# A change to a kernel

A Trainium2 kernel in Tile for eight cores. Each change is traced through the code before it is run; then its result is given, and at the end why.

## The inputs

From the reference program:

~~~python
kernel_name = 'mk_xattn_seq_d2_seqx_r2_630cf9'
~~~

The reference program's inputs, by name, type and shape, before any split over the cores:

~~~text
x: bfloat16 [32, 224, 512]
ctx_512: bfloat16 [32, 750, 256]
L0_xattn_Wq: bfloat16 [512, 512]
L0_xattn_bq: bfloat16 [512]
L0_xattn_Wk: bfloat16 [256, 512]
L0_xattn_bk: bfloat16 [512]
L0_xattn_Wv: bfloat16 [256, 512]
L0_xattn_bv: bfloat16 [512]
L0_xattn_gamma: bfloat16 [512]
L0_xattn_beta: bfloat16 [512]
L1_xattn_Wq: bfloat16 [512, 512]
L1_xattn_bq: bfloat16 [512]
L1_xattn_Wk: bfloat16 [256, 512]
L1_xattn_bk: bfloat16 [512]
L1_xattn_Wv: bfloat16 [256, 512]
L1_xattn_bv: bfloat16 [512]
L1_xattn_gamma: bfloat16 [512]
L1_xattn_beta: bfloat16 [512]
~~~

## The kernel

This version passes the check below.

~~~python
import math
import concourse.bass as bass
from concourse import mybir
from concourse.libnrt import (
    PhysicalAddress,
    get_dma_mask_from_physical,
    logical_to_physical_core_id,
)
from concourse.masks import make_identity
AF = mybir.ActivationFunctionType
ALU = mybir.AluOpType
BF = mybir.dt.bfloat16
F32 = mybir.dt.float32
PSUM = bass.MemoryType.PSUM
NB = 4
T = 224
TH = 112
M = 750
MP = 125
NJ = 6
E = 512
LS = 32
L = 256
EC = 320
SCALE = 1.0 / math.sqrt(E)
EPS = 1e-6
def input_shard_spec():
    b = (("core_a", "core_b", "hbm"), None, None)
    return {"x": b, "ctx_512": b, "L1_xattn_Wk": (("core_a", "core_b", "hbm"), None)}
def kernel(tc, ins, outs):
    nc = tc.nc
    out = outs[0]
    nc.scalar.preload_act_table_set("natural_log_exp_and_others")
    with (
        tc.tile_pool(name="const", bufs=1) as cp,
        tc.tile_pool(name="work", bufs=2) as wp,
        tc.tile_pool(name="ps", bufs=1, space=PSUM) as pp,
    ):
        wq, wk, wv, bkc, gb, bb = {}, {}, {}, {}, {}, {}
        W = {(l, n): ins[f"L{l}_xattn_{n}"][:] for l in (0, 1) for n in ("Wq", "Wk", "Wv", "bk", "bv", "gamma", "beta")}
        for l in (0, 1):
            wq[l] = cp.tile([128, 4, E], BF, name=f"wq{l}")
            wk[l] = cp.tile([128, 2, E] if l == 0 else [LS, E], BF, name=f"wk{l}")
            wv[l] = cp.tile([128, 2, E], BF, name=f"wv{l}")
            bkc[l] = cp.tile([128, 4] if l else [4, 128], BF, name=f"bkc{l}")
            gb[l] = cp.tile([TH, E], BF, name=f"gb{l}")
            bb[l] = cp.tile([TH, E], BF, name=f"bb{l}")
        gcol = cp.tile([128, 4], BF, name="gcol")
        xn = cp.tile([113, 2 * NB, E], BF, name="xn")
        yn = cp.tile([113, 2 * NB, E], BF, name="yn")
        cn = cp.tile([MP, NB, NJ, L], BF, name="cn")
        def load_w(l):
            nc.sync.dma_start(out=wk[l][:], in_=W[l, "Wk"].rearrange("(k p) e -> p k e", p=128) if l == 0 else W[l, "Wk"])
            wqr = W[l, "Wq"].rearrange("(k p) e -> p k e", p=128)
            bkr = W[l, "bk"].rearrange("(k p) -> p k", p=128) if l else W[l, "bk"].rearrange("(k p) -> k p", p=128)
            nc.sync.dma_start(out=bkc[l][:], in_=bkr)
            nc.sync.dma_start(out=wq[l][:, 0:2, :], in_=wqr[:, 0:2, :])
            nc.sync.dma_start(out=wq[l][:, 2:4, :], in_=wqr[:, 2:4, :])
        def load_x(b):
            nc.sync.dma_start(out=xn[0:TH, 2 * b:2 * b + 2, :], in_=ins["x"][b].rearrange("(h p) e -> p h e", p=TH))
        def load_c(b):
            nc.sync.dma_start(out=cn[:, b], in_=ins["ctx_512"][b].rearrange("(j p) l -> p j l", p=MP))
        with tc.manual_schedule(engines={mybir.EngineType.PE, mybir.EngineType.Activation, mybir.EngineType.DVE, mybir.EngineType.Pool}):
            wz = cp.tile([128, 512], BF, name="wz")
            nc.vector.memset(wz[:], 0.0)
            wps = pp.tile([128, 512], F32, name="tr", bufs=1)
            for _ in range(7):
                nc.tensor.matmul(wps[:], wz[:, 0:128], wz[:], start=True, stop=True)
            load_x(0)
            load_w(0)
            load_c(0)
            load_x(1)
            load_c(1)
            nc.sync.dma_start(out=wv[0][:], in_=W[0, "Wv"].rearrange("(k p) e -> p k e", p=128))
            nc.gpsimd.dma_start(out=xn[TH:113, :, :], in_=W[0, "bv"].unsqueeze(0).unsqueeze(0).to_broadcast([1, 2 * NB, E]))
            nc.gpsimd.dma_start(out=yn[TH:113, :, :], in_=W[1, "bv"].unsqueeze(0).unsqueeze(0).to_broadcast([1, 2 * NB, E]))
            nc.gpsimd.dma_start(out=gcol[:], in_=W[0, "gamma"].rearrange("(k p) -> p k", p=128))
            load_x(2)
            load_c(2)
            load_w(1)
            load_x(3)
            load_c(3)
            for l in (0, 1):
                if l == 1:
                    nc.sync.dma_start(out=wv[1][:], in_=W[1, "Wv"].rearrange("(k p) e -> p k e", p=128))
                nc.sync.dma_start(out=gb[l][:], in_=W[l, "gamma"].unsqueeze(0).to_broadcast([TH, E]))
                nc.sync.dma_start(out=bb[l][:], in_=W[l, "beta"].unsqueeze(0).to_broadcast([TH, E]))
            idn = cp.tile([128, 128], BF, name="idn")
            make_identity(nc, idn[:])
            ipat = cp.tile([113, 2, TH], BF, name="ipat")
            for h in range(2):
                nc.vector.tensor_copy(ipat[:, h, :], idn[0:113, 0:TH])
            ipat_fix = ipat
            epsc = cp.tile([128, 1], F32, name="epsc")
            nc.vector.memset(epsc[:], EPS)
            rz = [cp.tile([MP, NJ, 32], BF, name=f"rz{i}") for i in range(2)]
            rzw = cp.tile([MP, NJ, 113], BF, name="rzw")
            sel = cp.tile([128, 2, 113], BF, name="sel")
            for t in rz + [sel]:
                nc.vector.memset(t[:], 0.0)
            for h in range(2):
                nc.vector.memset(sel[64 * h:64 * h + 64, h, TH:113], 1.0)
            nc.gpsimd.memset(rzw[:], 0.0)
            ctxT = cp.tile([128, NB, 2, NJ, 128], BF, name="ctxT")
            xT = [cp.tile([128, 4, NB * T], BF, name=f"xT{l}") for l in (0, 1)]
            def tpose(dst, src, on_act):
                if on_act:
                    nc.scalar.activation(dst, src, AF.Copy)
                else:
                    nc.vector.tensor_copy(dst, src)
            A0 = cp.tile([128, 4, L + 2], BF, name="A0")
            a1own = cp.tile([128, 4, LS], BF, name="a1own")
            a1s = cp.tile([128, 4, 2], BF, name="a1s")
            a1all = cp.tile([128, 4, L], BF, name="a1all")
            wT = {}
            banks = {"lg": 2, "qk": 1, "sp": 1, "pc": 1, "pr": 2, "tr": 1}
            def w_tk():
                wqT = cp.tile([128, 4, 4, 128], BF, name="wqT1")
                wkT = cp.tile([128, 4, LS + 1], BF, name="wkT1")
                wT[1] = (wqT, wkT)
                tk = pp.tile([128, 4, LS], BF, name="tr", bufs=1)
                for ft in range(4):
                    nc.tensor.transpose(tk[:, ft, :], wk[1][:, ft * 128:ft * 128 + 128], idn[0:LS, 0:LS])
                def ev():
                    nc.vector.tensor_copy(wkT[:, :, 0:LS], tk[:])
                    nc.vector.tensor_copy(wkT[:, :, LS], bkc[1][:])
                return ev
            def w_tq(q, on_act):
                wqT = wT[1][0]
                tq = pp.tile([128, 2, 4, 128], BF, name="tr", bufs=1)
                for i in range(2):
                    for ft in range(4):
                        et = 2 * q + i
                        nc.tensor.transpose(tq[:, i, ft, :], wq[1][:, et, ft * 128:ft * 128 + 128], idn[:])
                return lambda: tpose(wqT[:, 2 * q:2 * q + 2], tq[:], on_act)
            def w_a(et, bank):
                wqT, wkT = wT[0]
                ap = pp.tile([128, 512], F32, name=bank, bufs=banks[bank])
                for ft in range(4):
                    nc.tensor.matmul(ap[:, 0:L + 1], wqT[:, et, ft, :], wkT[:, ft, :], start=(ft == 0), stop=(ft == 3))
                def ev():
                    if et % 2:
                        nc.vector.tensor_copy(A0[:, et, 0:L + 1], ap[:, 0:L + 1])
                    else:
                        nc.scalar.activation(A0[:, et, 0:L + 1], ap[:, 0:L + 1], AF.Copy)
                return ev
            def w_a1(cc):
                wqT, wkT = wT[1]
                ap = pp.tile([128, 4, 64], F32, name="tr", bufs=1)
                for et in range(4):
                    for ft in range(4):
                        nc.tensor.matmul(ap[:, et, 0:LS + 1], wqT[:, et, ft, :], wkT[:, ft, :],
                                         start=(ft == 0), stop=(ft == 3))
                def ev():
                    g = gcol[:].unsqueeze(2)
                    nc.vector.tensor_tensor(a1own[:], ap[:, :, 0:LS], g.to_broadcast([128, 4, LS]), op=ALU.mult)
                    nc.vector.tensor_tensor(a1s[:, :, 0:1], ap[:, :, LS:LS + 1], g, op=ALU.mult)
                    n = cc.remote_dma_broadcast_einops(a1all[:].rearrange("p t (r l) -> p t r l", r=8), a1own[:],
                                                       remote_sem=cc.sems[len(legs)], repeat="R p t l -> S p t R l")
                    cc.wait_inc(cc.sems[len(legs)], n, acquire=[a1all[:]])
                return ev
            def a_lhs(l, et, lt):
                if l == 0:
                    return A0[:, et, lt * 128:lt * 128 + 128]
                return a1all[:, et, lt * 128:lt * 128 + 128]
            def a_col(l, et):
                return (A0[:, et, L:L + 1] if l == 0 else a1s[:, et, 0:1]).to_broadcast([128, 128])
            def prep_x(b, bank="tr", on_act=False):
                t = pp.tile([128, 4, 2, TH], BF, name=bank, bufs=banks[bank])
                for h in range(2):
                    for et in range(4):
                        nc.tensor.transpose(t[:, et, h, :], xn[0:TH, 2 * b + h, et * 128:et * 128 + 128], idn[0:TH, 0:TH])
                return lambda: tpose(xT[0][:, :, b * T:b * T + T], t[:].rearrange("p e h t -> p e (h t)"), on_act)
            def prep_c(b, lt, on_act, bank="tr"):
                t = pp.tile([128, 8, 128], BF, name=bank, bufs=banks[bank])
                for j in range(NJ):
                    nc.tensor.transpose(t[:, j, 0:MP], cn[:, b, j, lt * 128:lt * 128 + 128], idn[0:MP, 0:MP])
                return lambda: tpose(ctxT[:, b, lt, :, 0:MP], t[:, 0:NJ, 0:MP], on_act)
            class Step:
                def __init__(self, l, b):
                    self.l, self.b = l, b
                def q(self):
                    l, b = self.l, self.b
                    qk = pp.tile([128, 2, T], F32, name="qk", bufs=1)
                    for lt in range(2):
                        for et in range(4):
                            nc.tensor.matmul(qk[:, lt, :], a_lhs(l, et, lt),
                                             xT[l][:, et, b * T:b * T + T], start=(et == 0), stop=(et == 3))
                    sp = pp.tile([128, 512], F32, name="sp", bufs=1)
                    for et in range(4):
                        nc.tensor.matmul(sp[:, 0:T], a_col(l, et), xT[l][:, et, b * T:b * T + T],
                                         start=(et == 0), stop=(et == 3))
                    self.qk_t, self.s_t = qk, sp
                def qev(self):
                    qk = self.qk_t
                    self.qkT = wp.tile([128, 2, T], BF, name="qkT")
                    nc.scalar.activation(self.qkT[:], qk[:], AF.Copy)
                    self.lo = wp.tile([MP, NJ, T], F32, name="lo")
                    self.nm = wp.tile([MP, NJ], F32, name="nm")
                    self.zs = wp.tile([MP, NJ], F32, name="zs")
                    self.P = wp.tile([MP, NJ, T], BF, name="P")
                    self.lg = {}
                def sev(self):
                    self.sb = wp.tile([128, T], F32, name="sb")
                    nc.scalar.activation(self.sb[:], self.s_t[:, 0:T], AF.Copy)
                def logits(self, jp, i0=None):
                    if i0 != 1:
                        self.lg[jp] = pp.tile([MP, 2, 256], F32, name="lg", bufs=2)
                    lg = self.lg[jp]
                    for i in range(2) if i0 is None else (i0,):
                        j = 2 * jp + i
                        for lt in range(2):
                            nc.tensor.matmul(lg[:, i, 0:T], ctxT[:, self.b, lt, j, 0:MP], self.qkT[:, lt, :],
                                             start=(lt == 0), stop=(lt == 1))
                def ttr(self, j):
                    nc.vector.tensor_tensor_reduce(self.lo[:, j, :], self.lg[j // 2][:, j % 2, 0:T], self.sb[0:MP, :],
                                                   -SCALE, 3.0e38, op0=ALU.add, op1=ALU.min,
                                                   accum_out=self.nm[:, j:j + 1])
                def ex(self, j):
                    nc.scalar.activation(self.P[:, j, :], self.lo[:, j, :], AF.Exp, bias=self.nm[:, j:j + 1], scale=-1.0,
                                         accum_out=self.zs[:, j:j + 1])
                def rc(self, j0, j1):
                    if j0 == 0:
                        self.r = wp.tile([MP, NJ], F32, name="r")
                        self.rz = rz[self.b % 2]
                        self.cs_t = wp.tile([MP, NJ, L], BF, name="cs")
                    nc.vector.reciprocal(self.r[:, j0:j1], self.zs[:, j0:j1])
                def rzc(self, wide=False):
                    nc.vector.tensor_copy(rzw[:, :, TH] if wide else self.rz[:, :, 0], self.r[:])
                def cs(self, j, eng=nc.vector):
                    if eng is nc.scalar:
                        nc.scalar.activation(self.cs_t[:, j, :], cn[:, self.b, j, :], AF.Copy, scale=self.r[:, j:j + 1])
                        return
                    eng.tensor_scalar(self.cs_t[:, j, :], cn[:, self.b, j, :], self.r[:, j:j + 1], None, op0=ALU.mult)
                def p1(self):
                    self.p1_t = pp.tile([128, 512], F32, name="sp", bufs=1)
                    for i in range(3):
                        for g in range(4):
                            j, h = g % 2 * 3 + i, g // 2
                            nc.tensor.matmul(self.p1_t[32 * g:32 * g + 32, 0:TH], self.rz[:, j, :],
                                             self.P[:, j, h * TH:h * TH + TH], start=(i == 0), stop=(i == 2),
                                             tile_position=(0, 32 * g))
                def p1e(self):
                    self.pq = wp.tile([128, TH], BF, name="pq")
                    nc.vector.tensor_copy(self.pq[:], self.p1_t[:, 0:TH])
                def p1z(self):
                    for h in range(2):
                        nc.tensor.matmul(self.p1_t[0:113, 256 + h * TH:256 + h * TH + TH], sel[:, h, :], self.pq[:],
                                         start=True, stop=True)
                def lmev(self):
                    self.lm = wp.tile([113, 2, TH], BF, name="lm")
                    nc.vector.tensor_tensor(self.lm[:].rearrange("p h t -> p (h t)"), self.p1_t[0:113, 256:256 + T],
                                            ipat[:].rearrange("p h t -> p (h t)"), op=ALU.add)
                def p1h(self, t0, t1):
                    self.p1_t = pp.tile([128, 512], F32, name="sp" if t0 == 0 else "tr", bufs=1)
                    for j in range(NJ):
                        nc.tensor.matmul(self.p1_t[0:113, t0:t1], rzw[:, j, :], self.P[:, j, t0:t1],
                                         start=(j == 0), stop=False)
                    nc.tensor.matmul(self.p1_t[0:113, t0:t1], idn[0:TH, 0:113], idn[0:TH, 0:TH],
                                     start=False, stop=True)
                def lmevh(self, t0, t1):
                    if t0 == 0:
                        self.lm = wp.tile([113, 2, TH], BF, name="lm")
                    nc.scalar.activation(self.lm[:].rearrange("p h t -> p (h t)")[:, t0:t1], self.p1_t[0:113, t0:t1], AF.Copy)
                def pc(self, lt, js, t0=0, t1=T, last=None):
                    if not hasattr(self, "pc_t"):
                        self.pc_t = pp.tile([128, 2, T], F32, name="pc" if t0 == 0 else "qk", bufs=1)
                    if not hasattr(self, "pcT"):
                        self.pcT = wp.tile([128, 2, T], BF, name="pcT")
                    full = t1 - t0 == T
                    for j in js:
                        first = j == js[0] if not full else (lt == 0 and j == 2)
                        end = j == (last if full else js[-1])
                        nc.tensor.matmul(self.pc_t[:, lt, t0:t1], self.cs_t[:, j, lt * 128:lt * 128 + 128],
                                         self.P[:, j, t0:t1], start=first, stop=end)
                def pcev(self, t0=0, t1=T):
                    nc.scalar.activation(self.pcT[:, :, t0:t1], self.pc_t[:, :, t0:t1], AF.Copy)
                def pr(self, h):
                    l, b = self.l, self.b
                    res = xn if l == 0 else yn
                    if h == 0:
                        self.st = wp.tile([TH, 2, 6], F32, name="st")
                        self.mv = wp.tile([TH, 2, 2], F32, name="mv")
                        self.rs_t = wp.tile([TH, 2], F32, name="rs")
                        self.nmr = wp.tile([TH, 2], F32, name="nmr")
                        self.n = wp.tile([TH, 2, E], BF, name="n")
                        self.prs = {}
                    pr = self.prs[h] = pp.tile([TH, E], F32, name="pr", bufs=2)
                    nc.tensor.matmul(pr[:], self.lm[:, h, :], res[:, 2 * b + h, :], start=True, stop=False)
                    for lt in range(2):
                        nc.tensor.matmul(pr[:], self.pcT[:, lt, h * TH:h * TH + TH], wv[l][:, lt, :],
                                         start=False, stop=(lt == 1))
                def bn(self, h, part=0):
                    if part != 2:
                        nc.vector.bn_stats(self.st[:, h, :], self.prs[h][:])
                    if part != 1:
                        nc.vector.bn_aggr(self.mv[:, h, :], self.st[:, h, :])
                def rs(self, h0=0, h1=2):
                    rs, mv = self.rs_t[:, h0:h1], self.mv[:, h0:h1]
                    nc.scalar.activation(rs, mv[:, :, 1], AF.Ln, bias=epsc[0:TH, :])
                    nc.scalar.activation(rs, rs, AF.Exp, scale=-0.5)
                def nmrc(self, h0=0, h1=2):
                    nc.vector.scalar_tensor_tensor(self.nmr[:, h0:h1], self.mv[:, h0:h1, 0], -1.0,
                                                   self.rs_t[:, h0:h1], op0=ALU.mult, op1=ALU.mult)
                def final1(self, h, one=False):
                    self.t = wp.tile([TH, E], BF, name="g")
                    for e in (slice(0, E),) if one else (slice(0, E // 2), slice(E // 2, E)):
                        nc.vector.scalar_tensor_tensor(self.t[:, e], self.prs[h][:, e], self.mv[:, h, 0:1],
                                                       gb[1][:, e], op0=ALU.subtract, op1=ALU.mult)
                def final2(self, h, e0, e1):
                    nc.vector.scalar_tensor_tensor(fin[self.b, h][:, e0:e1], self.t[:, e0:e1], self.rs_t[:, h:h + 1],
                                                   bb[1][:, e0:e1], op0=ALU.mult, op1=ALU.add)
                def norm(self, h):
                    nc.scalar.activation(self.n[:, h, :], self.prs[h][:], AF.Identity, bias=self.nmr[:, h:h + 1],
                                         scale=self.rs_t[:, h:h + 1])
                def ntr(self, on_act):
                    t = pp.tile([128, 4, 2, TH], BF, name="tr", bufs=1)
                    for h in range(2):
                        for et in range(4):
                            nc.tensor.transpose(t[:, et, h, :], self.n[:, h, et * 128:et * 128 + 128], idn[0:TH, 0:TH])
                    return lambda: tpose(xT[1][:, :, self.b * T:self.b * T + T],
                                         t[:].rearrange("p e h t -> p e (h t)"), on_act)
                def affine(self, h, eng, part=0, e0=0, e1=E):
                    if part != 2:
                        if e0 == 0:
                            self.g = wp.tile([TH, E], BF, name="g")
                        eng.tensor_tensor(self.g[:, e0:e1], self.n[:, h, e0:e1], gb[self.l][:, e0:e1], op=ALU.mult)
                    if part != 1:
                        dst = yn[0:TH, 2 * self.b + h, e0:e1] if self.l == 0 else fin[self.b, h][:, e0:e1]
                        eng.tensor_tensor(dst, self.g[:, e0:e1], bb[self.l][:, e0:e1], op=ALU.add)
            HE = E // 2
            halves = [[(h, 0, HE), (h, HE, E)] for h in range(2)]
            whole = [[(h, 0, E)] for h in range(2)]
            pieces = {0: whole, 1: halves, 2: halves, 3: [whole[0], halves[1]]}
            keys = [(b, p) for b in range(NB) for ps in pieces[b] for p in ps]
            cuts = {(b, p): [(e, e + HE) for e in range(p[1], p[2], HE)] for b, p in keys}
            legs = [(key, c) for key in keys for c in cuts[key]]
            recv = {(key, c): cp.tile([TH, 8, c[1] - c[0]], BF, name=f"recv{key[0]}_{key[1][0]}_{c[0]}")
                    for key, c in legs}
            fin = {(b, h): cp.tile([TH, E], BF, name=f"fin{b}_{h}") for b in range(NB) for h in range(2)}
            def send(cc, b, pc):
                key = (b, pc)
                h, e0, e1 = pc
                src_t = fin[b, h][:, e0:e1]
                done = cc.sems[len(legs) + 1]
                for arm in tc.SwitchCoreId([mybir.EngineType.Pool, mybir.EngineType.SP], n=128):
                    me = arm.logical % 8
                    base = arm.logical - me
                    root = logical_to_physical_core_id(base, arm.node_id_4)
                    if me:
                        pa = PhysicalAddress.from_phys(root, node_id=arm.node_id_4)
                        mask = get_dma_mask_from_physical(arm.pa.phys, root)
                        for c in cuts[key]:
                            cc.remote_dma(recv[key, c][:, me], fin[b, h][:, c[0]:c[1]],
                                          remote_sem=cc.sems[legs.index((key, c))], pid=pa.pnc, routing_id=pa.rid,
                                          dma_engine_mask=mask, local_sem=done)
                        if key == keys[-1]:
                            cc.wait_inc(done, len(legs) * bin(mask).count("1"),
                                        acquire_for_writing=[t[:] for t in fin.values()], block_collective=True)
                    else:
                        if key == keys[0]:
                            cc.wait_entry_barrier(synchronizes=[t[:] for t in recv.values()])
                        n_inc = 0
                        for k in range(1, 8):
                            src = logical_to_physical_core_id(base + k, arm.node_id_4)
                            n_inc += bin(get_dma_mask_from_physical(src, root)).count("1")
                        ov = out[:].rearrange("(r b) (h p) e -> p r b h e", b=NB, p=TH)
                        nc.sync.dma_start(out=ov[:, 0, b, h, e0:e1], in_=fin[b, h][:, e0:e1])
                        for c in cuts[key]:
                            rv = recv[key, c]
                            cc.wait_inc(cc.sems[legs.index((key, c))], n_inc, acquire=[rv[:]])
                            nc.sync.dma_start(out=ov[:, 1:8, b, h, c[0]:c[1]], in_=rv[:, 1:8])
            S = [Step(0, b) for b in range(NB)] + [Step(1, b) for b in range(NB)]
            wqT0 = cp.tile([128, 4, 4, 128], BF, name="wqT0")
            wkT0 = cp.tile([128, 4, L + 1], BF, name="wkT0")
            wT[0] = (wqT0, wkT0)
            prep_x(0, "pc")()
            tk = [pp.tile([128, 2 * L + 4], BF, name=n, bufs=banks[n]) for n in ("tr", "sp")]
            for ft in range(4):
                for lt in range(2):
                    nc.tensor.transpose(tk[ft // 2][:, ft % 2 * L + lt * 128:ft % 2 * L + lt * 128 + 128],
                                        wk[0][:, lt, ft * 128:ft * 128 + 128], idn[:])
            nc.tensor.transpose(tk[1][:, 2 * L:2 * L + 4], bkc[0][:], idn[0:4, 0:4])
            nc.scalar.activation(wkT0[:, 0:2, 0:L], tk[0][:, 0:2 * L].rearrange("p (k l) -> p k l", k=2), AF.Copy)
            nc.vector.tensor_copy(wkT0[:, 2:4, 0:L], tk[1][:, 0:2 * L].rearrange("p (k l) -> p k l", k=2))
            nc.vector.tensor_copy(wkT0[:, :, L], tk[1][:, 2 * L:2 * L + 4])
            def w_tq0(et):
                tq = pp.tile([128, 4, 128], BF, name=("pr", "pr", "lg", "lg")[et], bufs=2)
                for ft in range(4):
                    nc.tensor.transpose(tq[:, ft, :], wq[0][:, et, ft * 128:ft * 128 + 128], idn[:])
                if et % 2:
                    nc.scalar.activation(wqT0[:, et], tq[:], AF.Copy)
                else:
                    nc.vector.tensor_copy(wqT0[:, et], tq[:])
            w_tq0(0)
            w_tq0(1)
            w_tq0(2)
            ea = [w_a(0, "qk")]
            w_tq0(3)
            ea.append(w_a(1, "pc"))
            ea.pop(0)()
            ea.append(w_a(2, "sp"))
            ea.pop(0)()
            ea.append(w_a(3, "lg"))
            ea.pop(0)()
            ev = [prep_c(0, 0, False, "pr"), prep_c(0, 1, True, "pr")]
            ea.pop(0)()
            S[0].q()
            for e in ev:
                e()
            S[0].qev()
            S[0].sev()
            fill = {
                0: "x1 c10 c11 x2 c20 c21",
                1: "tk tq0 tq1 x3",
                2: "a c30 c31 n0",
                3: "- - n1",
                4: "- - n2",
                5: "- - n3",
            }
            def filler(w, k):
                bank = "pr" if k == 0 else "tr"
                if w[0] == "x":
                    return prep_x(int(w[1]), on_act=True)
                if w[0] == "c":
                    return prep_c(int(w[1]), int(w[2]), w == "c20", bank)
                if w[0] == "n":
                    return S[int(w[1])].ntr(k == 2)
                if w == "tk":
                    return w_tk()
                if w[:2] == "tq":
                    return w_tq(int(w[2]), False)
                return w_a1(cc)
            with tc.collective(replica_groups=[list(range(8))], shared_outs=[t[:] for t in recv.values()] + [a1all[:]],
                               sems=len(legs) + 2) as cc:
                pend = []
                late = lambda: None
                for k in range(8):
                    nx = S[k]
                    pv = S[k - 1] if k >= 1 else None
                    qq = S[k + 1] if k + 1 < 8 else None
                    fl = fill.get(k, "").split()
                    def fpe():
                        w = fl.pop(0) if fl else "-"
                        if w != "-":
                            for u in w.split(","):
                                pend.append(filler(u, k))
                    def fev():
                        while pend:
                            pend.pop(0)()
                    if not pv:
                        fpe()
                    nx.logits(0, 0)
                    if pv:
                        pv.p1z()
                        pv.lmev()
                    nx.logits(0, 1)
                    nx.logits(1)
                    fev()
                    for j in range(4):
                        nx.ttr(j)
                        nx.ex(j)
                    if pv:
                        pv.pr(0)
                        pv.bn(0, 1)
                    nx.rc(0, 2)
                    if pv:
                        pv.bn(0, 2)
                        if k == 7:
                            pv.rs(0, 1)
                    if k == 6:
                        nx.cs(1, nc.scalar)
                    if k >= 6:
                        late()
                    if k < 7:
                        nx.cs(0, nc.gpsimd)
                    if k < 6:
                        nx.cs(1, nc.gpsimd)
                        late()
                    late = lambda: None
                    fpe()
                    nx.logits(2)
                    fev()
                    nx.ttr(4)
                    nx.ttr(5)
                    if k == 7:
                        nx.rc(2, 4)
                        pv.nmrc(0, 1)
                    nx.ex(4)
                    if k == 7:
                        pv.norm(0)
                    nx.ex(5)
                    if k == 7:
                        nx.cs(0, nc.scalar)
                        h0, h1 = (0, TH), (TH, T)
                        js = (1, 2, 3, 4, 0, 5)
                        pv.pr(1)
                        for j in range(1, 4):
                            nx.cs(j)
                        nx.rc(4, 5)
                        nx.cs(4)
                        pv.affine(0, nc.vector, 0, 0, HE)
                        pv.affine(0, nc.gpsimd, 1, HE, E)
                        send(cc, pv.b, pieces[pv.b][0][0])
                        pv.affine(0, nc.gpsimd, 2, HE, E)
                        send(cc, pv.b, pieces[pv.b][0][1])
                        nx.rc(5, 6)
                        nx.cs(5)
                        nx.rzc(True)
                        pv.bn(1)
                        warm = pp.tile([128, 512], F32, name="tr", bufs=1)
                        for _ in range(6):
                            nc.tensor.matmul(warm[:], wz[:, 0:128], wz[:], start=True, stop=True)
                        for lt in range(2):
                            nx.pc(lt, js, *h0)
                        nx.pcev(*h0)
                        nx.p1h(*h0)
                        nx.lmevh(*h0)
                        pv.rs(1, 2)
                        pv.final1(1, True)
                        for p in pieces[pv.b][1]:
                            pv.final2(*p)
                            send(cc, pv.b, p)
                        del nx.pc_t
                        nx.pc(0, js, *h1)
                        nx.pr(0)
                        nx.pc(1, js, *h1)
                        nx.pcev(*h1)
                        nx.p1h(*h1)
                        nx.lmevh(*h1)
                        nx.pr(1)
                        nx.bn(0)
                        nx.rs(0, 1)
                        nx.final1(0, True)
                        nx.final2(0, 0, E)
                        send(cc, NB - 1, pieces[NB - 1][0][0])
                        nx.bn(1)
                        nx.rs(1, 2)
                        nx.final1(1)
                        for p in pieces[NB - 1][1]:
                            nx.final2(*p)
                            send(cc, NB - 1, p)
                        break
                    nx.rc(2, 4)
                    split = pv and pv.l == 1
                    if pv:
                        pv.pr(1)
                    fpe()
                    if k < 3:
                        nx.cs(2)
                        nx.cs(3)
                        fev()
                        if pv:
                            pv.bn(1)
                    else:
                        pv.bn(1, 1)
                        nx.cs(2)
                        nx.cs(3)
                    if qq:
                        qq.q()
                        qq.qev()
                    fpe()
                    nx.rc(4, 6)
                    if k >= 3:
                        pv.bn(1, 2)
                    nx.cs(4)
                    nx.cs(5)
                    nx.rzc()
                    if pv:
                        pv.rs()
                        pv.nmrc()
                    if qq:
                        qq.sev()
                    fev()
                    ja, jb = ((2, 3, 1), (4, 5, 0)) if k == 6 else ((2, 3, 0, 1), (4, 5))
                    nx.pc(0, ja)
                    nx.pc(1, ja)
                    nx.p1()
                    nx.p1e()
                    nx.pc(0, jb)
                    nx.pc(1, jb, last=jb[-1])
                    if pv:
                        pv.norm(0)
                        if k == 6:
                            pv.norm(1)
                        nx.pcev()
                        if k < 6:
                            pv.norm(1)
                        if split:
                            ec = EC if k < 6 else E
                            if ec < E:
                                pv.affine(0, nc.vector, 0, 0, ec)
                                pv.affine(0, nc.gpsimd, 0, ec, E)
                                send(cc, pv.b, pieces[pv.b][0][0])
                            else:
                                pv.affine(0, nc.vector, 1)
                                for p in pieces[pv.b][0]:
                                    pv.affine(0, nc.vector, 2, p[1], p[2])
                                    send(cc, pv.b, p)
                    else:
                        nx.pcev()
                    fpe()
                    if k < 3:
                        fev()
                    if not pv:
                        fpe()
                        fev()
                    assert not fl
                    if pv and pv.l == 1:
                        pv.affine(1, nc.gpsimd, 1, *pieces[pv.b][1][0][1:])
                        def late(pv=pv):
                            for p in pieces[pv.b][1]:
                                if p[1]:
                                    pv.affine(1, nc.gpsimd, 1, *p[1:])
                                pv.affine(1, nc.gpsimd, 2, *p[1:])
                                send(cc, pv.b, p)
                    elif pv:
                        pv.affine(0, nc.gpsimd)
                        def late(pv=pv):
                            pv.affine(1, nc.gpsimd)
~~~

## The check

Each version is built for the chip and then run in the instruction-level simulator with its race detector on. The run must end, and the outputs must be finite and agree with the reference within bounds. A version can fail by a data race, a semaphore race, a deadlock, NaN or inf, wrong values, a read of memory that it has not written, or a refusal by the build. The simulator fills memory that was never written with NaN and refuses most reads of bytes that still belong to an earlier tile. Tile gives a tile its slot at its first write; tiles of one tag take their slots in the order in which the code first writes them, while other ready work may be reordered; a deadlock over slots is found when the kernel is built.

## Change 1, to the kernel above

~~~diff
--- before.py
+++ after.py
@@ -307,9 +307,9 @@
                     for e in (slice(0, E),) if one else (slice(0, E // 2), slice(E // 2, E)):
                         nc.vector.scalar_tensor_tensor(self.t[:, e], self.prs[h][:, e], self.mv[:, h, 0:1],
                                                        gb[1][:, e], op0=ALU.subtract, op1=ALU.mult)
-                def final2(self, h, e0, e1):
-                    nc.vector.scalar_tensor_tensor(fin[self.b, h][:, e0:e1], self.t[:, e0:e1], self.rs_t[:, h:h + 1],
-                                                   bb[1][:, e0:e1], op0=ALU.mult, op1=ALU.add)
+                def final2(self, h, e0, e1, eng=nc.vector):
+                    eng.scalar_tensor_tensor(fin[self.b, h][:, e0:e1], self.t[:, e0:e1], self.rs_t[:, h:h + 1],
+                                              bb[1][:, e0:e1], op0=ALU.mult, op1=ALU.add)
                 def norm(self, h):
                     nc.scalar.activation(self.n[:, h, :], self.prs[h][:], AF.Identity, bias=self.nmr[:, h:h + 1],
                                          scale=self.rs_t[:, h:h + 1])
@@ -519,7 +519,7 @@
                         pv.rs(1, 2)
                         pv.final1(1, True)
                         for p in pieces[pv.b][1]:
-                            pv.final2(*p)
+                            pv.final2(*p, eng=nc.gpsimd if p[1] else nc.vector)
                             send(cc, pv.b, p)
                         del nx.pc_t
                         nx.pc(0, js, *h1)
~~~

### Trace

1. Hunk 1 alters `final2`: a parameter `eng=nc.vector` is added and the instruction becomes `eng.scalar_tensor_tensor(...)`. Its operands `fin[self.b, h]`, `self.t` (tag `g`), `self.rs_t` and `bb[1]`, its shapes and its ops are unchanged. Hunk 2 alters one call in the `k == 7` branch: `pv.final2(*p, eng=nc.gpsimd if p[1] else nc.vector)`. No pool tag, PSUM bank, semaphore count or slice is edited.

2. Names first. The default `eng=nc.vector` is evaluated when the class body runs, where `nc` is already bound. `cs` has the same kind of default. `nx.final2(0, 0, E)` and `nx.final2(*p)` pass no engine, so both stay on VectorE.

3. Which pieces move? At k=7, `pv` is `S[6]`, so l=1 and b=2. `pieces[2]` is `halves`, and `pieces[2][1]` is [(1, 0, 256), (1, 256, 512)]. The first trip has `p[1]` = 0 and stays on VectorE. The second and last has `p[1]` = 256 and goes to GpSimd. Exactly one instruction moves, on a [112, 256] operand.

4. Does that instruction touch PSUM from GpSimd? The Trainium skill's PSUM page says GpSimd cannot. The PSUM reader is `final1`, with `self.prs[h][:, e]`, and it stays on `nc.vector`. `final2` reads `self.t`, a bf16 tile of `wp`; `self.rs_t[:, 1:2]`, F32 of `wp`; and `bb[1]`, bf16 of `cp`. It writes `fin[2, 1]` in `cp`. All four are in SBUF, so no PSUM access moves.

5. Is the form legal there? GpSimd already runs `tensor_scalar` with a [P,1] F32 pointer in `cs(0, nc.gpsimd)`, and two-input `tensor_tensor` in `affine`. The moved form joins a pointer scalar and a second tensor, with mult and add. The operands start at partition 0, the column offset of 256 bf16 elements is aligned, and the shapes agree at [112, 256]. The Trainium skill does not say that GpSimd lacks this form, nor that it has it. This stays as the remaining risk of a refusal.

6. Are the inputs written? `pv.rs(1, 2)` writes `rs_t[:, 1:2]` on ScalarE: Ln, then Exp. `pv.final1(1, True)` writes all 512 columns of `self.t` on VectorE in one instruction. `bb[1]` is filled by the early DMA. Each is written under the name that is read, before the call in program order. Tile tracks RAW dependencies between engines and emits the semaphores, so GpSimd waits for VectorE and ScalarE.

7. Could the slots of `g` be reused too early? `wp` has two buffers. After this `t` come two more `g` tiles, from `nx.final1(0, True)` and `nx.final1(1)`. The second of them takes the slot of this `t`. Its release now depends on the GpSimd read as well as the VectorE read, because releases depend on all accessors. VectorE therefore may wait on GpSimd before `nx.final1(1)`. No unordered overwrite follows.

8. Does that wait make a cycle? GpSimd's order near the end is the `affine` halves with their sends, then `send` of (1, 0, 256), the moved `final2`, `send` of (1, 256, 512), and then S[7]'s sends. The moved instruction needs only `t`, `rs_t` and `bb[1]`, all produced before any S[7] final work. Nothing queued ahead of it on GpSimd needs `nx.final1(1)`. The edge points forward only.

9. Can the root's waits hold GpSimd for ever? The `SwitchCoreId` arms span Pool and SP, and on the root `cc.wait_inc` for (1, 0, 256) may stand before the moved instruction. The increments come from cores 1 to 7, each sending its own first half, which VectorE computed. Those cores do not wait for root output there. The final `done` wait belongs to `keys[-1]`, after all sends. GpSimd compute already follows a send in `pv.affine(0, nc.gpsimd, 2, HE, E)`, so this interleaving adds delay and no cycle.

10. Is `fin[2, 1][:, 256:512]` safe? The two writes cover disjoint columns. The matching remote DMA or root `dma_start` of that half follows its write in program order and depends on it. Leg count, `legs.index` and `n_inc` are untouched, so semaphore totals stay.

11. Do GpSimd's cores read across partitions? The operation is elementwise on rows 0 to 111, and its producers are other engines with semaphores. The shared SBUF port with VectorE blocks one side, which costs time only. The same two ops are applied to the same operands, so any rounding difference would be small.

12. Weighing: no race, cycle, space or value fault was found. The riskiest new access is GpSimd's read of `self.t[:, 256:512]`, closed by the tracked dependency on `pv.final1(1, True)`. The leading doubt is a refusal of `scalar_tensor_tensor` on GpSimd. The forecast is that the version passes.

Verdict before the run: it passes the check (chance of passing: 73 in 100).

### Result

The version was refused by the build.

~~~text
ValueError: I-3185: Engine Pool is invalid for TensorScalarPtr instruction. Must be DVE. A scalar_tensor_tensor runs only on the Vector engine (DVE), and the compiler refuses the program. Use nc.vector.scalar_tensor_tensor
~~~

## Why change 1 failed

Another version passed the same check. Against the failing version:

~~~diff
--- before.py
+++ after.py
@@ -302,16 +302,16 @@
                 def nmrc(self, h0=0, h1=2):
                     nc.vector.scalar_tensor_tensor(self.nmr[:, h0:h1], self.mv[:, h0:h1, 0], -1.0,
                                                    self.rs_t[:, h0:h1], op0=ALU.mult, op1=ALU.mult)
-                def final1(self, h, one=False):
+                def final1(self, h, *es):
                     self.t = wp.tile([TH, E], BF, name="g")
-                    for e in (slice(0, E),) if one else (slice(0, E // 2), slice(E // 2, E)):
+                    for e in es:
                         nc.vector.scalar_tensor_tensor(self.t[:, e], self.prs[h][:, e], self.mv[:, h, 0:1],
                                                        gb[1][:, e], op0=ALU.subtract, op1=ALU.mult)
-                def final2(self, h, e0, e1, eng=nc.vector):
-                    eng.scalar_tensor_tensor(fin[self.b, h][:, e0:e1], self.t[:, e0:e1], self.rs_t[:, h:h + 1],
-                                              bb[1][:, e0:e1], op0=ALU.mult, op1=ALU.add)
-                def norm(self, h):
-                    nc.scalar.activation(self.n[:, h, :], self.prs[h][:], AF.Identity, bias=self.nmr[:, h:h + 1],
+                def final2(self, h, e0, e1):
+                    nc.vector.scalar_tensor_tensor(fin[self.b, h][:, e0:e1], self.t[:, e0:e1], self.rs_t[:, h:h + 1],
+                                                   bb[1][:, e0:e1], op0=ALU.mult, op1=ALU.add)
+                def norm(self, h, e0=0):
+                    nc.scalar.activation(self.n[:, h, e0:E], self.prs[h][:, e0:E], AF.Identity, bias=self.nmr[:, h:h + 1],
                                          scale=self.rs_t[:, h:h + 1])
                 def ntr(self, on_act):
                     t = pp.tile([128, 4, 2, TH], BF, name="tr", bufs=1)
@@ -517,10 +517,11 @@
                         nx.p1h(*h0)
                         nx.lmevh(*h0)
                         pv.rs(1, 2)
-                        pv.final1(1, True)
-                        for p in pieces[pv.b][1]:
-                            pv.final2(*p, eng=nc.gpsimd if p[1] else nc.vector)
-                            send(cc, pv.b, p)
+                        pv.final1(1, slice(0, HE))
+                        pv.nmrc(1, 2)
+                        pv.final2(1, 0, HE)
+                        pv.norm(1, HE)
+                        send(cc, pv.b, pieces[pv.b][1][0])
                         del nx.pc_t
                         nx.pc(0, js, *h1)
                         nx.pr(0)
@@ -529,14 +530,17 @@
                         nx.p1h(*h1)
                         nx.lmevh(*h1)
                         nx.pr(1)
-                        nx.bn(0)
+                        nx.bn(0, 1)
+                        pv.affine(1, nc.vector, 0, HE, E)
+                        send(cc, pv.b, pieces[pv.b][1][1])
+                        nx.bn(0, 2)
                         nx.rs(0, 1)
-                        nx.final1(0, True)
+                        nx.final1(0, slice(0, E))
                         nx.final2(0, 0, E)
                         send(cc, NB - 1, pieces[NB - 1][0][0])
                         nx.bn(1)
                         nx.rs(1, 2)
-                        nx.final1(1)
+                        nx.final1(1, slice(0, HE), slice(HE, E))
                         for p in pieces[NB - 1][1]:
                             nx.final2(*p)
                             send(cc, NB - 1, p)
~~~

The second trip of `for p in pieces[pv.b][1]` is `p = (1, 256, 512)`. Its `p[1]` is 256, so `pv.final2(*p, eng=nc.gpsimd if p[1] else nc.vector)` issues one `scalar_tensor_tensor` through `nc.gpsimd`. The message gives the deciding rule: a `scalar_tensor_tensor` runs only on the Vector engine, and the instruction it names is `TensorScalarPtr` on engine Pool. It labels the instruction only I-3185, which no printed line ties to a call, but this is the only `scalar_tensor_tensor` call that is not on `nc.vector`.

The kernel's other GpSimd arithmetic does not cover it. `cs(0, nc.gpsimd)` is a `tensor_scalar` with a [P,1] pointer and `affine` on Pool is `tensor_tensor`; both passed. In the starting kernel the same instruction passed because `final2` named `nc.vector`.

Hunk 1 restores that fixed engine in `final2`, and hunk 2 drops the `eng=` argument. The second half then no longer uses `final2`: `pv.norm(1, HE)` normalises it on ScalarE after `pv.nmrc(1, 2)`, and hunk 3 finishes it with `pv.affine(1, nc.vector, 0, HE, E)`, two `tensor_tensor` instructions. The illegal instruction is gone, so this cures the fault.

On a chip. The build refuses this version, so no program exists and nothing reaches a chip.

The trace in hindsight. Step 5 reached the right place and left it open: "does not say that GpSimd lacks this form, nor that it has it". It leaned on `tensor_scalar` and `tensor_tensor`, which are other instructions; neither shows that `scalar_tensor_tensor` is accepted. The printed code held a hint: `nmrc`, `final1` and `final2` all name `nc.vector`, while `cs` and `affine` take an engine. That is no proof, but it made step 5 the deciding doubt, and step 12 named it and still forecast a pass.

Step 9 was wrong on another point. It asked whether `cc.wait_inc` could hold GpSimd on the root. Without `block_collective=True` that call executes nothing and holds no engine; later accesses to the acquired `recv` tile wait. Step 9's answer of no cycle stands, for this simpler reason. No second fault was claimed.

To carry over. When a change moves an instruction to GpSimd, settle whether that exact instruction is allowed there: a Pool `tensor_scalar` or `tensor_tensor` that builds does not vouch for `scalar_tensor_tensor`, which the builder accepts only on VectorE.
